# A change to a kernel

A Trainium2 kernel in Tile for eight cores. Each change is traced through the code before it is run; then its result is given, and at the end why.

## The inputs

From the reference program:

~~~python
kernel_name = 'mk_cond_seq_d2_seqx_r2_c563f6'
~~~

The reference program's inputs, by name, type and shape, before any split over the cores:

~~~text
x: bfloat16 [8, 512, 512]
cond_2048: bfloat16 [8, 1024]
mask_BxSx1_fk1: bfloat16 [8, 512, 1]
mask_BxS_ff1: bfloat16 [8, 512]
L0_cond_ln_w: bfloat16 [512]
L0_cond_ln_b: bfloat16 [512]
L0_cond_Wq: bfloat16 [512, 512]
L0_cond_bq: bfloat16 [512]
L0_cond_Wk: bfloat16 [512, 512]
L0_cond_bk: bfloat16 [512]
L0_cond_Wv: bfloat16 [512, 512]
L0_cond_bv: bfloat16 [512]
L0_cond_W_emb: bfloat16 [1024, 1024]
L0_cond_b_emb: bfloat16 [1024]
L0_cond_ln2_w: bfloat16 [512]
L0_cond_ln2_b: bfloat16 [512]
L0_cond_W_out: bfloat16 [512, 512]
L0_cond_b_out: bfloat16 [512]
L1_cond_norm_w: bfloat16 [512]
L1_cond_norm_b: bfloat16 [512]
L1_cond_q_w: bfloat16 [512, 512]
L1_cond_q_b: bfloat16 [512]
L1_cond_k_w: bfloat16 [512, 512]
L1_cond_k_b: bfloat16 [512]
L1_cond_v_w: bfloat16 [512, 512]
L1_cond_v_b: bfloat16 [512]
L1_cond_emb_w: bfloat16 [1024, 1024]
L1_cond_emb_b: bfloat16 [1024]
L1_cond_sb_norm_w: bfloat16 [512]
L1_cond_sb_norm_b: bfloat16 [512]
L1_cond_out_w: bfloat16 [512, 512]
L1_cond_out_b: bfloat16 [512]
~~~

## The kernel

This version passes the check below.

~~~python
from concourse import bass, mybir
from concourse.libnrt import PhysicalAddress, get_dma_mask_from_physical, logical_to_physical_core_id
BF = mybir.dt.bfloat16
F32 = mybir.dt.float32
ALU = mybir.AluOpType
ACTF = mybir.ActivationFunctionType
AX = mybir.AxisListType
P = 128
T = 512
D = 512
NT = 4
EPS = 1e-5
def input_shard_spec():
    b = ("core_a", "core_b", "hbm")
    return {
        "x": (b, None, None),
        "cond_2048": (b, None),
        "mask_BxSx1_fk1": (b, None, None),
        "mask_BxS_ff1": (b, None),
    }
SAFE_LO, SAFE_HI = 1e-30, 1e30
SAFE_SCORE2 = 3600.0
def kernel(tc, ins, outs):
    nc = tc.nc
    out = outs[0]
    V, S, G, PE = nc.vector, nc.scalar, nc.gpsimd, nc.tensor
    branch_engines = [mybir.EngineType.PE, mybir.EngineType.DVE, mybir.EngineType.Activation]
    import contextlib
    with contextlib.ExitStack() as ctx:
        cst = ctx.enter_context(tc.sbuf_pool(name="cst", bufs=1))
        wp = ctx.enter_context(tc.sbuf_pool(name="wp", bufs=1))
        act = ctx.enter_context(tc.sbuf_pool(name="act", bufs=1))
        rot = ctx.enter_context(tc.sbuf_pool(name="rot", bufs=2))
        fbk = ctx.enter_context(tc.sbuf_pool(name="fbk", bufs=1))
        psA = ctx.enter_context(tc.psum_pool(name="psA", bufs=2))
        psB = ctx.enter_context(tc.psum_pool(name="psB", bufs=4))
        def bank(dt=F32):
            if dt == F32:
                return psB.tile([P, 512], F32, name="bk", tag="bk")
            return psB.tile([P, 1024], BF, name="bkh", tag="bk")
        x_sb = act.tile([P, NT, D], BF, name="x_sb")
        xd = ins["x"][0].rearrange("(t p) d -> p t d", p=P)
        for t in range(NT):
            nc.sync.dma_start(out=x_sb[:, t, :], in_=xd[:, t, :])
        where = {}
        def load_rows(rows, names, eng, pos):
            p0 = 0
            for name in names:
                v = ins[name]
                if name == "mask_BxSx1_fk1":
                    v = v[0].rearrange("s o -> (s o)")
                elif len(v.shape) == 2:
                    v = v[0]
                r = v.shape[0] // P
                eng.dma_start(out=rows[p0:p0 + r, :], in_=v.rearrange("(r p) -> r p", p=P))
                where[name] = (pos + p0, r)
                p0 += r
            return p0
        rowsA = cst.tile([16, P], BF, name="rowsA")
        rowsB = cst.tile([64, P], BF, name="rowsB")
        NA = load_rows(rowsA, ["L0_cond_ln_w", "L0_cond_ln_b", "mask_BxSx1_fk1", "L0_cond_bq"], nc.scalar, 0)
        def load_w(name, eng, pieces=2, tag=None):
            w = wp.tile([P, 4, D], BF, name="w_" + name, tag=tag or name)
            src = ins[name].rearrange("(c p) d -> p c d", p=P)
            step = 4 // pieces
            for i in range(pieces):
                eng.dma_start(out=w[:, i * step:(i + 1) * step, :], in_=src[:, i * step:(i + 1) * step, :])
            return w
        def load_bc(ap, name, eng):
            t_ = cst.tile([P, D], BF, name=name)
            eng.dma_start(out=t_[:], in_=ap.to_broadcast([P, D]))
            return t_
        wk0 = load_w("L0_cond_Wk", nc.sync)
        m0bc = load_bc(ins["mask_BxSx1_fk1"].rearrange("o s q -> o (s q)"), "m0bc", nc.sync)
        wv0 = load_w("L0_cond_Wv", nc.sync, 1)
        bv0 = load_bc(ins["L0_cond_bv"].rearrange("(o d) -> o d", o=1), "bv0", nc.sync)
        wq0 = load_w("L0_cond_Wq", nc.sync, 1)
        bo0 = load_bc(ins["L0_cond_b_out"].rearrange("(o d) -> o d", o=1), "bo0", nc.sync)
        m1bc = load_bc(ins["mask_BxS_ff1"][:, :], "m1bc", nc.sync)
        bv1 = load_bc(ins["L1_cond_v_b"].rearrange("(o d) -> o d", o=1), "bv1", nc.sync)
        NB = load_rows(rowsB, ["mask_BxS_ff1", "cond_2048", "L0_cond_ln2_w", "L0_cond_ln2_b", "L0_cond_b_emb",
                               "L1_cond_norm_w", "L1_cond_norm_b", "L1_cond_q_b", "L1_cond_k_b",
                               "L1_cond_sb_norm_w", "L1_cond_sb_norm_b", "L1_cond_emb_b"], nc.sync, NA)
        def load_emb(name, eng):
            w = wp.tile([P, 8, 2 * D], BF, name="we_" + name)
            src = ins[name].rearrange("(c p) d -> p c d", p=P)
            for i in range(4):
                eng.dma_start(out=w[:, 2 * i:2 * i + 2, :], in_=src[:, 2 * i:2 * i + 2, :])
            return w
        we0 = load_emb("L0_cond_W_emb", nc.sync)
        wo0 = load_w("L0_cond_W_out", nc.sync, 1)
        bq0r = cst.tile([1, D], BF, name="bq0r")
        nc.sync.dma_start(out=bq0r[:], in_=ins["L0_cond_bq"].rearrange("(o d) -> o d", o=1))
        we1 = load_emb("L1_cond_emb_w", nc.sync)
        wq1 = load_w("L1_cond_q_w", nc.sync, 1)
        wk1 = load_w("L1_cond_k_w", nc.sync, 1)
        wv1 = load_w("L1_cond_v_w", nc.sync, 1)
        bo1 = load_bc(ins["L1_cond_out_b"].rearrange("(o d) -> o d", o=1), "bo1", nc.sync)
        wo1 = load_w("L1_cond_out_w", nc.sync, 1, "L0_cond_Wk")
        region1 = tc.manual_schedule(engines={mybir.EngineType.PE, mybir.EngineType.Activation, mybir.EngineType.DVE,
                                              mybir.EngineType.Pool})
        ctx1 = contextlib.ExitStack()
        ctx1.enter_context(region1)
        warm = cst.tile([P, D], BF, name="warm")
        V.memset(warm[:], 0.0)
        mhalf = cst.tile([P, NT], F32, name="mhalf")
        V.memset(mhalf[:], -0.5)
        ones1 = cst.tile([1, P], BF, name="ones1")
        V.memset(ones1[:], 1.0)
        onesc = cst.tile([P, 1], BF, name="onesc")
        V.memset(onesc[:], 1.0)
        mean = cst.tile([P, P], BF, name="mean")
        V.memset(mean[:], 1.0 / P)
        tiny = cst.tile([P, 1], F32, name="tiny")
        S.activation(out=tiny[:], in_=mhalf[:, 0:1], func=ACTF.Exp)
        ident = cst.tile([P, P], BF, name="ident")
        G.memset(ident[:], 1.0)
        G.affine_select(out=ident[:], in_=ident[:], compare_op=ALU.is_equal, fill=0.0, base=0,
                        pattern=[[-1, P]], channel_multiplier=1)
        pair = cst.tile([P, 2], BF, name="pair")
        G.memset(pair[:], 0.0)
        for hh in range(2):
            G.memset(pair[64 * hh:64 * hh + 64, hh:hh + 1], 1.0)
        heads = cst.tile([P, 4], BF, name="heads")
        G.memset(heads[:], 0.0)
        for h in range(4):
            G.memset(heads[32 * h:32 * h + 32, h:h + 1], 1.0)
        att_bd = cst.tile([P, 4, P], BF, name="att_bd")
        V.memset(att_bd[:], 0.0)
        def keep_busy(n):
            wps = bank()
            for i in range(n):
                PE.matmul(wps[:], lhsT=warm[:, :P], rhs=warm[:], start=True, stop=True)
        keep_busy(13)
        colA = cst.tile([P, NA], F32, name="colA")
        colB = cst.tile([P, NB], F32, name="colB")
        def columns(rows, n, col):
            colp = bank(BF)
            PE.transpose(colp[:, :n], rows[:n, :], ident[:n, :n])
            S.activation(out=col[:], in_=colp[:, :n], func=ACTF.Copy)
        def cvs(name):
            a, r = where[name]
            return colA[:, a:a + r] if a < NA else colB[:, a - NA:a - NA + r]
        def cv(name, c):
            return cvs(name)[:, c:c + 1]
        class Norm:
            def __init__(self, src, z, tag, zsrc=None, chunks=1):
                self.src, self.z, self.tag, self.chunks = src, z, tag, chunks
                self.zsrc = src if zsrc is None else zsrc
                self.st = rot.tile([P, chunks, 6], F32, name="stt", tag="stt" + tag)
                join(self)
            def moments(self):
                for k in range(self.chunks):
                    self.chunk(k)
            def chunk(self, k):
                w = D // self.chunks
                V.bn_stats(out=self.st[:, k, :], in_=self.src[:, k * w:(k + 1) * w])
            def gathered(self):
                V.bn_aggr(out=self.mv, in_=self.st[:])
            def apply(self, cols=slice(0, D)):
                V.tensor_scalar(out=self.z[:, cols], in0=self.zsrc[:, cols], scalar1=self.mv[:, 0:1], scalar2=self.rs, op0=ALU.subtract, op1=ALU.mult)
        def join(*norms):
            n, tag = len(norms), norms[0].tag
            mv = rot.tile([P, n, 2], F32, name="mv", tag="mv%d" % n + tag)
            rs = rot.tile([P, n], F32, name="rs", tag="rs%d" % n + tag)
            for i, n_ in enumerate(norms):
                n_.all_mv, n_.all_rs = mv, rs
                n_.mv, n_.rs = mv[:, i, :], rs[:, i:i + 1]
        def rstd(norm):
            V.tensor_scalar(out=norm.all_rs[:], in0=norm.all_mv[:, :, 1], scalar1=EPS, scalar2=None, op0=ALU.add)
            G.tensor_tensor(out=norm.all_rs[:], in0=norm.all_rs[:], in1=mhalf[:, :norm.all_rs.shape[1]], op=ALU.pow)
        def stats(*norms):
            join(*norms)
            for f in (Norm.moments, Norm.gathered):
                for n_ in norms:
                    f(n_)
            rstd(norms[0])
        def turned(z, tiles):
            wd = P * len(tiles)
            tps = [bank(BF), bank(BF)]
            for i, t in enumerate(tiles):
                for c in range(4):
                    o = (c % 2) * wd + i * P
                    PE.transpose(tps[c // 2][:, o:o + P], z[:, t, c * P:(c + 1) * P], ident[:])
            return tps
        def transposed(z, w, b, dst, tiles, only_dve=False):
            wd = P * len(tiles)
            n0 = tiles[0] * P
            tps = turned(z, tiles)
            for c in (0, 2, 1, 3):
                src = tps[c // 2][:, (c % 2) * wd:(c % 2 + 1) * wd]
                d = dst[:, c, n0:n0 + wd]
                if c < 2 or only_dve:
                    V.tensor_scalar(out=d, in0=src, scalar1=w(c), scalar2=b(c), op0=ALU.mult, op1=ALU.add)
                else:
                    S.activation(out=d, in_=src, func=ACTF.Identity, scale=w(c), bias=b(c))
        def mask_weight(mbc, name, tag):
            mm = cst.tile([P, 1], F32, name="mm" + tag)
            V.tensor_reduce(out=mm[:], in_=mbc[:], axis=AX.X, op=ALU.max)
            em = cst.tile([P, NT], F32, name="em" + tag)
            V.tensor_scalar(out=em[:], in0=cvs(name), scalar1=mm[:], scalar2=1e6, op0=ALU.subtract, op1=ALU.mult)
            emb = cst.tile([P, NT], BF, name="embb" + tag)
            S.activation(out=emb[:], in_=em[:], func=ACTF.Exp)
            emv = cst.tile([P, NT], F32, name="emv" + tag)
            V.tensor_tensor(out=emv[:], in0=emb[:], in1=cvs(name), op=ALU.mult)
            return mm, emb, emv
        def value_bias(bv, emv, tag):
            bvm = act.tile([P, NT, D], BF, name="bvm" + tag, tag="bvm" + tag)
            for t in range(NT):
                G.tensor_tensor(out=bvm[:, t, :], in0=bv[:], in1=emv[:, t:t + 1].to_broadcast([P, D]), op=ALU.mult)
            return bvm
        def all_true(good, n, total, tag):
            rows = good.shape[0]
            fp = bank()
            PE.matmul(fp[0:1, :n], lhsT=onesc[:rows, :], rhs=good, start=True, stop=True)
            cnt = cst.tile([1, 1], F32, name="cnt" + tag)
            V.tensor_reduce(out=cnt[:], in_=fp[0:1, :n], axis=AX.X, op=ALU.add)
            flag = cst.tile([1, 1], mybir.dt.int32, name="flag" + tag)
            V.tensor_scalar(out=flag[:], in0=cnt[:], scalar1=total - 0.5, scalar2=None, op0=ALU.is_lt)
            return flag
        def unsafe(flag, label, engines=branch_engines):
            return tc.If(nc.values_load(flag[0:1, 0:1], engines=engines, min_val=0, max_val=1), label=label, preferred_fallthrough_block=False)
        def with_bias(src, bo, tag):
            xb = act.tile([P, NT - 1, D], BF, name="xb" + tag, tag="xb")
            for t in range(NT - 1):
                G.tensor_tensor(out=xb[:, t, :], in0=src[:, t, :], in1=bo[:], op=ALU.add)
            return xb
        z0 = act.tile([P, NT, D], BF, name="z0", tag="z")
        xnT = act.tile([P, 4, T], BF, name="xnT", tag="xnT")
        ek = act.tile([P, NT, D], BF, name="ek", tag="e1")
        vv = act.tile([P, NT, D], BF, name="vv", tag="e3")
        eqT = act.tile([P, 4, T], BF, name="eqT", tag="e2")
        sums = cst.tile([P, 36], F32, name="sums")
        rec = cst.tile([P, 36], F32, name="rec")
        y0 = act.tile([P, NT, D], BF, name="y0", tag="e4")
        lnw, lnb = (lambda c: cv("L0_cond_ln_w", c)), (lambda c: cv("L0_cond_ln_b", c))
        def key(t):
            kp = bank()
            for c in range(4):
                PE.matmul(kp[:], lhsT=xnT[:, c, t * P:(t + 1) * P], rhs=wk0[:, c, :], start=(c == 0), stop=(c == 3))
            S.activation(out=ek[:, t, :], in_=kp[:], func=ACTF.Exp)
        def query(j):
            qp = bank()
            for c in range(4):
                PE.matmul(qp[:], lhsT=wq0[:, c, j * P:(j + 1) * P], rhs=xnT[:, c, :], start=(c == 0), stop=(c == 3))
            S.activation(out=eqT[:, j, :], in_=qp[:], func=ACTF.Exp, bias=cv("L0_cond_bq", j))
        def value0(t):
            vp = bank()
            for c in range(4):
                PE.matmul(vp[:], lhsT=xnT[:, c, t * P:(t + 1) * P], rhs=wv0[:, c, :], start=(c == 0), stop=(c == 3))
            V.scalar_tensor_tensor(out=vv[:, t, :], in0=vp[:], scalar=emv0[:, t:t + 1], in1=bvm0[:, t, :], op0=ALU.mult, op1=ALU.add)
        n0 = [Norm(x_sb[:, t, :], z0[:, t, :], "a%d" % t) for t in range(NT)]
        join(n0[0], n0[1])
        join(n0[2], n0[3])
        n0[0].moments()
        n0[1].moments()
        n0[0].gathered()
        n0[1].gathered()
        rstd(n0[0])
        n0[2].moments()
        n0[0].apply()
        n0[1].apply()
        n0[3].moments()
        n0[2].gathered()
        n0[3].gathered()
        rstd(n0[2])
        columns(rowsA, NA, colA)
        transposed(z0, lnw, lnb, xnT, [0, 1])
        n0[2].apply()
        n0[3].apply()
        keep_busy(1)
        key(0)
        transposed(z0, lnw, lnb, xnT, [2, 3])
        mm0, em0, emv0 = mask_weight(m0bc, "mask_BxSx1_fk1", "0")
        bvm0 = value_bias(bv0, emv0, "0")
        key(1)
        key(2)
        key(3)
        value0(0)
        value0(1)
        sp = bank()
        for j in range(4):
            for t in range(NT):
                PE.matmul(sp[:, j:j + 1], lhsT=ek[:, t, j * P:(j + 1) * P], rhs=em0[:, t:t + 1], start=(t == 0), stop=(t == 3))
        V.tensor_copy(out=sums[:, 0:4], in_=sp[:, 0:4])
        V.reciprocal(out=rec[:, 0:4], in_=sums[:, 0:4])
        value0(2)
        value0(3)
        query(0)
        columns(rowsB, NB, colB)
        mm1, em1, emv1 = mask_weight(m1bc, "mask_BxS_ff1", "1")
        bvm1 = value_bias(bv1, emv1, "1")
        sig = cst.tile([P, 8], F32, name="sig")
        S.activation(out=sig[:], in_=cvs("cond_2048"), func=ACTF.Tanh, scale=0.5)
        V.tensor_scalar(out=sig[:], in0=sig[:], scalar1=1.0, scalar2=0.5, op0=ALU.add, op1=ALU.mult)
        silb = cst.tile([P, 8], BF, name="silb")
        V.tensor_tensor(out=silb[:], in0=sig[:], in1=cvs("cond_2048"), op=ALU.mult)
        query(1)
        def mix_k():
            ap_ = bank()
            for j in range(4):
                for t in range(NT):
                    PE.matmul(ap_[:, j * P:(j + 1) * P], lhsT=ek[:, t, j * P:(j + 1) * P], rhs=vv[:, t, j * P:(j + 1) * P],
                              start=(t == 0), stop=(t == 3))
            ap3 = ap_[:].rearrange("p (j l) -> p j l", j=4)
            for hh in range(2):
                sl = slice(64 * hh, 64 * hh + 64)
                V.tensor_tensor(out=att_bd[sl, :, sl], in0=ap3[sl, :, sl],
                                in1=rec[sl, 0:4].unsqueeze(2).to_broadcast([64, 4, 64]), op=ALU.mult)
        def mixed(t):
            yp = bank()
            for j in range(4):
                PE.matmul(yp[:, j * P:(j + 1) * P], lhsT=eqT[:, j, t * P:(t + 1) * P], rhs=att_bd[:, j, :], start=True, stop=True)
            V.tensor_tensor(out=y0[:, t, :].rearrange("p (h d) -> p h d", h=8), in0=yp[:].rearrange("p (h d) -> p h d", h=8),
                            in1=rec[:, 4 + 8 * t:12 + 8 * t].unsqueeze(2).to_broadcast([P, 8, 64]), op=ALU.mult)
        mix_k()
        query(2)
        query(3)
        va = act.tile([P, NT, 16, 33], BF, name="va")
        for t in range(NT):
            G.tensor_copy(out=va[:, t, :, 32:33], in_=em1[:, t:t + 1].unsqueeze(2).to_broadcast([P, 16, 1]))
        keep_busy(2)
        sq_ = bank()
        for j in range(4):
            for t in range(NT):
                o = t * 8 + 2 * j
                PE.matmul(sq_[:, o:o + 2], lhsT=eqT[:, j, t * P:(t + 1) * P], rhs=pair[:], start=True, stop=True)
        V.tensor_copy(out=sums[:, 4:36], in_=sq_[:, 0:32])
        good = cst.tile([P, 36], BF, name="good")
        low = cst.tile([P, 36], BF, name="low")
        V.reciprocal(out=rec[:, 4:36], in_=sums[:, 4:36])
        V.tensor_scalar(out=low[:], in0=sums[:], scalar1=SAFE_LO, scalar2=None, op0=ALU.is_gt)
        V.scalar_tensor_tensor(out=good[:], in0=sums[:], scalar=SAFE_HI, in1=low[:], op0=ALU.is_lt, op1=ALU.mult)
        mixed(0)
        flag0 = all_true(good[:], 36, 36.0 * P, "0")
        mixed(1)
        def condition_half(we, ep, js):
            for j in js:
                for c in range(8):
                    PE.matmul(ep[:, j:j + 1], lhsT=we[:, c, j * P:(j + 1) * P], rhs=silb[:, c:c + 1], start=(c == 0), stop=(c == 7))
        def condition(we, be, tag):
            ep = bank()
            condition_half(we, ep, range(8))
            e = cst.tile([P, 8], F32, name="e" + tag)
            return ep, e, be
        def style_begin(out, t, res, bo, cols):
            PE.matmul(out, lhsT=mean[:], rhs=bo[:, cols], start=True, stop=False)
            PE.matmul(out, lhsT=ident[:], rhs=res[:, t, cols], start=False, stop=False)
        opa = psA.tile([P, 1024], F32, name="opa", tag="st")
        opb = psA.tile([P, 1024], F32, name="opb", tag="st")
        halves = [slice(0, 512), slice(512, 1024)]
        op0 = [(opa, opb)[t // 2][:, halves[t % 2]] for t in range(NT)]
        for t in range(NT):
            style_begin(op0[t], t, x_sb, bo0, slice(0, D))
        with unsafe(flag0, "l0"):
            mb = fbk.tile([1, T], F32, name="mb", tag="f_s")
            V.tensor_scalar(out=mb[:], in0=m0bc[0:1, :], scalar1=mm0[0:1, :], scalar2=1e6, op0=ALU.subtract, op1=ALU.mult)
            mbhi = fbk.tile([1, T], BF, name="mbhi", tag="f_p")
            V.tensor_copy(out=mbhi[:], in_=mb[:])
            mblo = fbk.tile([1, T], BF, name="mblo", tag="f_q")
            V.tensor_tensor(out=mblo[:], in0=mb[:], in1=mbhi[:], op=ALU.subtract)
            fmax = fbk.tile([P, 8], F32, name="fmax", tag="f_max")
            for j in range(4):
                kp = bank()
                for c in range(4):
                    PE.matmul(kp[:], lhsT=wk0[:, c, j * P:(j + 1) * P], rhs=xnT[:, c, :], start=(c == 0), stop=False)
                PE.matmul(kp[:], lhsT=ones1[:], rhs=mbhi[:], start=False, stop=False)
                PE.matmul(kp[:], lhsT=ones1[:], rhs=mblo[:], start=False, stop=True)
                V.tensor_reduce(out=fmax[:, j:j + 1], in_=kp[:], axis=AX.X, op=ALU.max, negate=True)
                fe = fbk.tile([P, T], BF, name="fe", tag="f_e")
                S.activation(out=fe[:], in_=kp[:], func=ACTF.Exp, bias=fmax[:, j:j + 1], accum_out=sums[:, j:j + 1])
                tp = bank(BF)
                for t in range(NT):
                    PE.transpose(tp[:, t * P:(t + 1) * P], fe[:, t * P:(t + 1) * P], ident[:])
                V.tensor_copy(out=ek[:, :, j * P:(j + 1) * P], in_=tp[:, :512].rearrange("p (t d) -> p t d", t=4))
            for t in range(NT):
                qp = bank()
                for c in range(4):
                    PE.matmul(qp[:], lhsT=xnT[:, c, t * P:(t + 1) * P], rhs=wq0[:, c, :], start=(c == 0), stop=False)
                PE.matmul(qp[:], lhsT=ones1[:], rhs=bq0r[:], start=False, stop=True)
                q3 = qp[:].rearrange("p (h d) -> p h d", h=8)
                fm = fbk.tile([P, 8], F32, name="fm", tag="f_max")
                V.tensor_reduce(out=fm[:], in_=q3, axis=AX.X, op=ALU.max)
                fq = fbk.tile([P, D], F32, name="fq", tag="f_q")
                V.tensor_tensor(out=fq[:].rearrange("p (h d) -> p h d", h=8), in0=q3,
                                in1=fm[:].unsqueeze(2).to_broadcast([P, 8, 64]), op=ALU.subtract)
                fe = fbk.tile([P, D], BF, name="feq", tag="f_e")
                S.activation(out=fe[:], in_=fq[:], func=ACTF.Exp)
                V.tensor_reduce(out=sums[:, 4 + 8 * t:12 + 8 * t], in_=fe[:].rearrange("p (h d) -> p h d", h=8), axis=AX.X, op=ALU.add)
                tp = bank(BF)
                for j in range(4):
                    PE.transpose(tp[:, j * P:(j + 1) * P], fe[:, j * P:(j + 1) * P], ident[:])
                V.tensor_copy(out=eqT[:, :, t * P:(t + 1) * P], in_=tp[:, :512].rearrange("p (j n) -> p j n", j=4))
                vp = bank()
                for c in range(4):
                    PE.matmul(vp[:], lhsT=xnT[:, c, t * P:(t + 1) * P], rhs=wv0[:, c, :], start=(c == 0), stop=(c == 3))
                V.tensor_tensor(out=vv[:, t, :], in0=vp[:], in1=bv0[:], op=ALU.add)
                V.tensor_scalar(out=vv[:, t, :], in0=vv[:, t, :], scalar1=cv("mask_BxSx1_fk1", t), scalar2=None, op0=ALU.mult)
            V.reciprocal(out=rec[:], in_=sums[:])
            mix_k()
            mixed(0)
            mixed(1)
        def conditioned(ep_e, lw, lb, tag):
            ep, e, be = ep_e
            V.tensor_tensor(out=e[:], in0=ep[:, :8], in1=cvs(be), op=ALU.add)
            A = cst.tile([P, 4], F32, name="A" + tag)
            B = cst.tile([P, 4], F32, name="B" + tag)
            V.scalar_tensor_tensor(out=A[:], in0=e[:, 0:4], scalar=1.0, in1=cvs(lw), op0=ALU.add, op1=ALU.mult)
            V.scalar_tensor_tensor(out=B[:], in0=e[:, 0:4], scalar=1.0, in1=cvs(lb), op0=ALU.add, op1=ALU.mult)
            V.tensor_tensor(out=B[:], in0=B[:], in1=e[:, 4:8], op=ALU.add)
            return A, B
        class Stylize:
            def __init__(self, y, z, tiles, A, B, wo, res, dst, tag, halves=False):
                self.__dict__.update(y=y, z=z, tiles=tiles, A=A, B=B, wo=wo, res=res, dst=dst, tag=tag, halves=halves)
                self.w = len(tiles) * P
            def stats(self):
                self.nm = [Norm(self.y[:, t, :], self.z[:, t, :], self.tag + str(i)) for i, t in enumerate(self.tiles)]
                stats(*self.nm)
            def apply(self):
                for n_ in self.nm:
                    n_.apply()
            def turn(self):
                w, A, B = self.w, self.A, self.B
                self.sT = rot.tile([P, 4, w], BF, name="sT", tag="sT")
                tps = turned(self.z, self.tiles)
                tp = [tps[c // 2][:, (c % 2) * w:(c % 2 + 1) * w] for c in range(4)]
                if not self.halves:
                    for c in range(2 if w == P else 4):
                        S.activation(out=self.sT[:, c, :], in_=tp[c], func=ACTF.Silu, scale=A[:, c:c + 1], bias=B[:, c:c + 1])
                    if w > P:
                        return
                    u2 = rot.tile([P, 2, w], BF, name="u2", tag="u")
                    for c in range(2):
                        V.tensor_scalar(out=u2[:, c, :], in0=tp[2 + c], scalar1=A[:, 2 + c:3 + c], scalar2=B[:, 2 + c:3 + c], op0=ALU.mult, op1=ALU.add)
                    S.activation(out=self.sT[:, 2:4, :], in_=u2[:], func=ACTF.Silu)
                    return
                self.u = rot.tile([P, 4, w], BF, name="u", tag="u")
                for c in range(4):
                    V.tensor_scalar(out=self.u[:, c, :], in0=tp[c], scalar1=A[:, c:c + 1], scalar2=B[:, c:c + 1], op0=ALU.mult, op1=ALU.add)
            def gate(self):
                th = rot.tile([P, 4, self.w], BF, name="th", tag="th", bufs=1)
                S.activation(out=th[:], in_=self.u[:], func=ACTF.Tanh)
                V.scalar_tensor_tensor(out=self.sT[:], in0=th[:], scalar=1.0, in1=self.u[:], op0=ALU.add, op1=ALU.mult)
            def project(self, i, half):
                t = self.tiles[i]
                if half == 0:
                    self.op = bank()
                for c in (2 * half, 2 * half + 1):
                    PE.matmul(self.op[:], lhsT=self.sT[:, c, i * P:(i + 1) * P], rhs=self.wo[:, c, :], start=(c == 0), stop=(c == 3))
                if half == 1:
                    V.tensor_tensor(out=self.dst(t), in0=self.op[:], in1=self.res(t), op=ALU.add)
            def lay(self):
                self.op = bank()
                style_begin(self.op[:], self.tiles[0], x1, bo1, slice(0, D))
            def cover(self):
                self.finish(self.op[:], 0, slice(0, D))
            def uncover(self):
                S.activation(out=self.dst(self.tiles[0]), in_=self.op[:], func=ACTF.Copy)
            def finish(self, out, i, cols):
                for c in range(4):
                    PE.matmul(out, lhsT=self.sT[:, c, i * P:(i + 1) * P], rhs=self.wo[:, c, cols], start=False, stop=(c == 3))
        parts = {}
        def value(t, half):
            if half == 0:
                parts["v"] = bank()
            vp = parts["v"]
            for c in (2 * half, 2 * half + 1):
                PE.matmul(vp[:], lhsT=xnT1[:, c, t * P:(t + 1) * P], rhs=wv1[:, c, :], start=(c == 0), stop=(c == 3))
            if half == 1:
                V.scalar_tensor_tensor(out=va[:, t, :, 0:32], in0=vp[:].rearrange("p (h d) -> p h d", h=16), scalar=emv1[:, t:t + 1],
                                       in1=bvm1[:, t, :].rearrange("p (h d) -> p h d", h=16), op0=ALU.mult, op1=ALU.add)
        nrm = cst.tile([P, 3], BF, name="nrm")
        sqq = act.tile([P, 4, T], BF, name="sqq", tag="e1")
        sqk = act.tile([P, 4, T], BF, name="sqk", tag="e3")
        half_a, half_b, whole = slice(0, 256), slice(256, 512), slice(0, 512)
        def project_q(j, r, act=False):
            pp = bank()
            w = r.stop - r.start
            for c in range(4):
                PE.matmul(pp[:, :w], lhsT=wq1[:, c, j * P:(j + 1) * P], rhs=xnT1[:, c, r], start=(c == 0), stop=(c == 3))
            if act:
                S.activation(out=qT[:, j, r], in_=pp[:, :w], func=ACTF.Identity, bias=cv("L1_cond_q_b", j))
            else:
                V.tensor_scalar(out=qT[:, j, r], in0=pp[:, :w], scalar1=cv("L1_cond_q_b", j), scalar2=None, op0=ALU.add)
            if r.start:
                for h in range(4):
                    hr = slice(32 * h, 32 * h + 32)
                    V.tensor_copy(out=qM[hr, j, h, :], in_=qT[hr, j, r])
            G.tensor_tensor(out=sqq[:, j, r], in0=qT[:, j, r], in1=qT[:, j, r], op=ALU.mult)
        def project_k(j, r, act=False, cs=(0, 1, 2, 3)):
            if cs[0] == 0:
                parts["k"] = bank()
            pp = parts["k"]
            w = r.stop - r.start
            for c in cs:
                PE.matmul(pp[:, :w], lhsT=wk1[:, c, j * P:(j + 1) * P], rhs=xnT1[:, c, r], start=(c == 0), stop=(c == 3))
            if cs[-1] < 3:
                return
            if act:
                S.activation(out=kT[:, j, r], in_=pp[:, :w], func=ACTF.Identity, bias=cv("L1_cond_k_b", j))
            else:
                V.tensor_scalar(out=kT[:, j, r], in0=pp[:, :w], scalar1=cv("L1_cond_k_b", j), scalar2=None, op0=ALU.add)
            G.tensor_tensor(out=sqk[:, j, r], in0=kT[:, j, r], in1=kT[:, j, r], op=ALU.mult)
        def norms(i):
            np_ = bank()
            ts = (range(NT), range(2), range(2, NT))[i]
            n = 0
            for j in range(4):
                for t in ts:
                    PE.matmul(np_[:, n:n + 4], lhsT=(sqk, sqq, sqq)[i][:, j, t * P:(t + 1) * P], rhs=heads[:], start=True, stop=True)
                    n += 4
            V.tensor_reduce(out=nrm[:, i:i + 1], in_=np_[:, :n], axis=AX.X, op=ALU.max)
        def bound_rows(i):
            bp = bank()
            for o, c in enumerate((0, i)):
                PE.matmul(bp[0:1, o * P:(o + 1) * P], lhsT=nrm[:, c:c + 1], rhs=ident[:], start=True, stop=True)
            nm = cst.tile([1, 2], F32, name="nm%d" % i)
            V.tensor_reduce(out=nm[:], in_=bp[0:1, :2 * P].rearrange("o (i p) -> o i p", i=2), axis=AX.X, op=ALU.max)
            ok = cst.tile([1, 1], F32, name="ok%d" % i)
            V.tensor_scalar(out=ok[:], in0=nm[:, 0:1], scalar1=nm[:, 1:2], scalar2=SAFE_SCORE2, op0=ALU.mult, op1=ALU.is_lt)
            flag = cst.tile([1, 1], mybir.dt.int32, name="flag1%d" % i)
            V.tensor_scalar(out=flag[:], in0=ok[:], scalar1=0.5, scalar2=None, op0=ALU.is_lt)
            flag1.append(flag)
        x1 = act.tile([P, NT, D], BF, name="x1")
        z1 = act.tile([P, NT, D], BF, name="z1", tag="z")
        z2 = act.tile([P, NT, D], BF, name="z2", tag="z2")
        xnT1 = act.tile([P, 4, T], BF, name="xnT1", tag="xnT")
        kT = act.tile([P, 4, T], BF, name="kT", tag="e2")
        qM = act.tile([P, 4, 4, 256], BF, name="qM")
        for j in range(4):
            G.memset(qM[:, j, :, :], 0.0)
        qT = act.tile([P, 4, T], BF, name="qT")
        Ah1 = cst.tile([P, 4], F32, name="Ah1")
        Bh1 = cst.tile([P, 4], F32, name="Bh1")
        full1 = []
        def style_weights(e1):
            A1, B1 = conditioned(e1, "L1_cond_sb_norm_w", "L1_cond_sb_norm_b", "1")
            V.tensor_scalar(out=Ah1[:], in0=A1[:], scalar1=0.5, scalar2=None, op0=ALU.mult)
            V.tensor_scalar(out=Bh1[:], in0=B1[:], scalar1=0.5, scalar2=None, op0=ALU.mult)
            full1.extend((A1, B1))
        n1 = [Norm(y0[:, t, :], z1[:, t, :], "b%d" % t) for t in range(NT)]
        sa = Stylize(y0, z1, [0, 1], None, None, wo0, None, None, "b")
        sb = Stylize(y0, z1, [2, 3], None, None, wo0, None, None, "b")
        full = slice(0, D)
        n2 = [Norm(op0[t], z2[:, t, :], "c%d" % t, zsrc=None if t < 2 else x1[:, t, :]) for t in range(NT)]
        S.activation(out=tiny[:], in_=rec[:, 0:1], func=ACTF.Silu)
        stats(n1[0], n1[1])
        mixed(2)
        n1[0].apply()
        n1[1].apply()
        e0 = condition(we0, "L0_cond_b_emb", "0")
        A0, B0 = conditioned(e0, "L0_cond_ln2_w", "L0_cond_ln2_b", "0")
        sa.A = sb.A = A0
        sa.B = sb.B = B0
        mixed(3)
        keep_busy(1)
        sa.turn()
        keep_busy(4)
        stats(n1[2], n1[3])
        n1[2].apply()
        n1[3].apply()
        sa.finish(op0[0], 0, full)
        sa.finish(op0[1], 1, full)
        sb.turn()
        e1 = bank(), cst.tile([P, 8], F32, name="e1"), "L1_cond_emb_b"
        condition_half(we1, e1[0], range(3))
        stats(n2[0], n2[1])
        S.activation(out=tiny[:], in_=sb.sT[:, 3, 0:1], func=ACTF.Exp)
        n2[0].apply()
        n2[1].apply()
        for t in (0, 1):
            S.activation(out=x1[:, t, :], in_=op0[t], func=ACTF.Copy)
        sb.finish(op0[2], 0, full)
        sb.finish(op0[3], 1, full)
        lnw1, lnb1 = (lambda c: cv("L1_cond_norm_w", c)), (lambda c: cv("L1_cond_norm_b", c))
        transposed(z2, lnw1, lnb1, xnT1, [0, 1])
        condition_half(we1, e1[0], range(3, 8))
        stats(n2[2], n2[3])
        style_weights(e1)
        project_k(0, half_a, True)
        project_q(0, half_a, True)
        for t in (2, 3):
            S.activation(out=x1[:, t, :], in_=op0[t], func=ACTF.Copy)
        project_k(1, half_a, True)
        n2[2].apply()
        n2[3].apply()
        project_q(1, half_a)
        ctx1.close()
        y1 = act.tile([P, NT, D], BF, name="y1", tag="z2")
        z3 = act.tile([P, NT, D], BF, name="z3", tag="z")
        o_sb = act.tile([P, NT, D], BF, name="o_sb", tag="e4")
        recvs = [act.tile([P, 7, D], BF, name="recv%d" % t) for t in range(NT)]
        def attention_true_max(tiles):
            mb = fbk.tile([P, T], F32, name="mb1", tag="f_q")
            V.tensor_scalar(out=mb[:], in0=m1bc[:], scalar1=mm1[:], scalar2=1e6, op0=ALU.subtract, op1=ALU.mult)
            fv = act.tile([P, NT, D], BF, name="fv", tag="e3")
            mcol = cvs("mask_BxS_ff1")
            xt = xnT1[:].rearrange("p c (t n) -> p c t n", t=NT)
            hf = fbk.tile([P, 4], F32, name="hf", tag="f_h")
            V.tensor_copy(out=hf[:], in_=heads[:])
            def one(ap):
                return ap.rearrange("p o n -> p (o n)")
            with tc.For_i(0, NT, 1) as t:
                vp = bank()
                for c in range(4):
                    PE.matmul(vp[:], lhsT=one(xt[:, c, bass.ds(t, 1), :]), rhs=wv1[:, c, :], start=(c == 0), stop=(c == 3))
                V.tensor_tensor(out=vp[:], in0=vp[:], in1=bv1[:], op=ALU.add)
                V.tensor_scalar(out=one(fv[:, bass.ds(t, 1), :]), in0=vp[:], scalar1=mcol[:, bass.ds(t, 1)], scalar2=None, op0=ALU.mult)
            with tc.For_i(0, 4, 1) as g:
                kg = one(kT[:, bass.ds(g, 1), :])
                with tc.For_i(0, 4, 1) as h:
                    for t in tiles:
                        sp_ = bank()
                        qg = fbk.tile([P, P], BF, name="qg", tag="f_g")
                        V.tensor_scalar(out=qg[:], in0=one(qT[:, bass.ds(g, 1), t * P:(t + 1) * P]), scalar1=hf[:, bass.ds(h, 1)],
                                        scalar2=None, op0=ALU.mult)
                        PE.matmul(sp_[:], lhsT=qg[:], rhs=kg, start=True, stop=True)
                        fs = fbk.tile([P, T], F32, name="fs", tag="f_s")
                        V.tensor_tensor(out=fs[:], in0=sp_[:], in1=mb[:], op=ALU.add)
                        fm = fbk.tile([P, 2], F32, name="fm1", tag="f_max")
                        V.tensor_reduce(out=fm[:, 0:1], in_=fs[:], axis=AX.X, op=ALU.max, negate=True)
                        fe = fbk.tile([P, T], BF, name="fe1", tag="f_e")
                        S.activation(out=fe[:], in_=fs[:], func=ACTF.Exp, bias=fm[:, 0:1], accum_out=fm[:, 1:2])
                        tp = bank(BF)
                        for m in range(NT):
                            PE.transpose(tp[:, m * P:(m + 1) * P], fe[:, m * P:(m + 1) * P], ident[:])
                        fp = fbk.tile([P, T], BF, name="fp1", tag="f_p")
                        V.tensor_copy(out=fp[:], in_=tp[:, :512])
                        yp = bank()
                        def heads_of(ap):
                            ap = ap.rearrange("p (g h d) -> p g h d", g=4, h=4)[:, bass.ds(g, 1), bass.ds(h, 1), :]
                            return ap.rearrange("p o u d -> p (o u d)")
                        for m in range(NT):
                            PE.matmul(yp[:, 0:32], lhsT=fp[:, m * P:(m + 1) * P], rhs=heads_of(fv[:, m, :]), start=(m == 0), stop=(m == 3))
                        V.reciprocal(out=fm[:, 0:1], in_=fm[:, 1:2])
                        V.tensor_scalar(out=heads_of(y1[:, t, :]), in0=yp[:, 0:32], scalar1=fm[:, 0:1], scalar2=None, op0=ALU.mult)
        od = out.rearrange("b (t p) d -> p b t d", p=P)
        blocks = [[0, 1], [2], [3]]
        last = len(blocks) - 1
        nlast = Norm(y1[:, 3, :], z3[:, 3, :], "e", chunks=4)
        NARROW = ((1, 0), (1, 1), (2, 1), (2, 2))
        class Group:
            def __init__(self, bi, g):
                self.bi, self.g, self.tiles = bi, g, blocks[bi]
                self.n = len(self.tiles)
                self.pt = None
                self.narrow = (bi, g) in NARROW
            def alloc(self):
                if self.pt is None:
                    self.pt = rot.tile([P, 4, 4, self.n * P], BF, name="pt", tag="pt", bufs=3)
            def weights(self, m, h, i):
                return self.pt[:, h, m, i * P:(i + 1) * P] if self.n == 2 or self.narrow else self.pt[:, m, h, :]
            def values(self, h):
                if h == 0:
                    if (self.bi, self.g) == (last, 3):
                        hold = psA.tile([P, 1024], F32, name="hold", tag="st")
                        self.yp = hold[:, :132].rearrange("p (i h d) -> p i h d", i=1, h=4)
                    else:
                        self.yp = psB.tile([P, self.n, 4, 33], F32, name="yp", tag="bk")
                for i in range(self.n):
                    for m in range(4):
                        mm = PE.matmul(self.yp[:, i, h, :], lhsT=self.weights(m, h, i), rhs=va[:, m, self.g * 4 + h, :],
                                  start=(m == 0), stop=(m == 3))
                if h == 3 and (self.bi, self.g) != (last, 3):
                    self.normalize()
            def normalize(self):
                    rc = rot.tile([P, self.n, 4, 1], F32, name="rc", tag="rc")
                    V.reciprocal(out=rc[:], in_=self.yp[:, :, :, 32:33])
                    for i, t in enumerate(self.tiles):
                        V.tensor_tensor(out=y1[:, t, self.g * P:(self.g + 1) * P].rearrange("p (h d) -> p h d", h=4), in0=self.yp[:, i, :, 0:32],
                                        in1=rc[:, i, :, :].to_broadcast([P, 4, 32]), op=ALU.mult)
                    if self.bi == last:
                        nlast.chunk(self.g)
        class Step:
            def __init__(self, grp, k):
                self.grp, self.k = grp, k
            def scores(self):
                g = self.grp.g
                self.st = psA.tile([P, 1024], F32, name="st", tag="st")
                if self.grp.n == 2:
                    for i in range(2):
                        m = self.k // 2 * 2 + i
                        for o in range(2):
                            h = 2 * (self.k % 2) + o
                            hr = slice(32 * h, 32 * h + 32)
                            PE.matmul(self.st[:, 512 * o + 256 * i:512 * o + 256 * i + 256], lhsT=kT[hr, g, m * P:(m + 1) * P],
                                      rhs=qT[hr, g, 0:256], start=True, stop=True)
                elif self.grp.narrow:
                    n0 = self.grp.tiles[0] * P
                    for m in range(4):
                        for o in range(2):
                            h = 2 * self.k + o
                            hr = slice(32 * h, 32 * h + 32)
                            PE.matmul(self.st[:, 512 * o + P * m:512 * o + P * m + P], lhsT=kT[hr, g, m * P:(m + 1) * P],
                                      rhs=qT[hr, g, n0:n0 + P], start=True, stop=True)
                else:
                    n0 = self.grp.tiles[0] * P - 256
                    for i in range(2):
                        m = 2 * self.k + i
                        PE.matmul(self.st[:, 512 * i:512 * i + 512].rearrange("p (h n) -> p h n", h=4), lhsT=kT[:, g, m * P:(m + 1) * P],
                                  rhs=qM[:, g, :, n0:n0 + P], start=True, stop=True)
            def exp(self):
                self.grp.alloc()
                if self.grp.n == 2:
                    h, m = 2 * (self.k % 2), self.k // 2 * 2
                    out_ = self.grp.pt[:, h:h + 2, m:m + 2, :].rearrange("p h m n -> p h (m n)")
                    in__ = self.st[:].rearrange("p (h c) -> p h c", h=2)
                else:
                    out_ = self.grp.pt[:, 2 * self.k:2 * self.k + 2, :, :].rearrange("p m h n -> p (m h n)")
                    in__ = self.st[:]
                S.activation(out=out_, in_=in__, func=ACTF.Exp)
        groups = [[Group(bi, g) for g in range(4)] for bi in range(len(blocks))]
        order = [(0, g, k) for ks in ((0, 1), (2, 3)) for g in (0, 1) for k in ks]
        for bi in range(len(blocks)):
            for g in range(4):
                order += [(bi, g, k) for k in range(2 * len(blocks[bi])) if (bi, g, k) not in order]
        steps = [Step(groups[bi][g], k) for bi, g, k in order]
        done_at = {(bi, g): i for i, (bi, g, k) in enumerate(order)}
        NS = len(steps)
        fill = {k: [] for k in range(NS + 8)}
        flag1, xb1 = [], []
        def at(k, f, *args):
            fill[k].append((f, args))
        def values_all(grp):
            for h in range(4):
                grp.values(h)
        def branch(bi):
            with unsafe(flag1[min(bi, 1)], "l1_%d" % bi, mybir.ALL_ENGINES):
                attention_true_max(blocks[bi])
                if bi == last:
                    for k in range(3):
                        nlast.chunk(k)
                    gl = groups[last][3]
                    V.tensor_copy(out=gl.yp[:, 0, :, 0:32], in_=y1[:, 3, 3 * P:4 * P].rearrange("p (h d) -> p h d", h=4))
                    V.memset(gl.yp[:, 0, :, 32:33], 1.0)
        sty = [Stylize(y1, z3, tiles, full1[0] if bi == last else Ah1, full1[1] if bi == last else Bh1, wo1,
                       lambda t: xb1[0][:, t, :], lambda t: o_sb[:, t, :], "d%d" % bi, halves=bi < last)
               for bi, tiles in enumerate(blocks)]
        arrivals = [slice(1, 4, 2), slice(5, 8, 2), slice(2, 5, 2), slice(6, 7)]
        with tc.collective(replica_groups=[list(range(8))], shared_outs=[r[:] for r in recvs], sems=NT + len(arrivals) - 1) as cc:
            def gather(t):
                recv = recvs[t]
                groups_ = [list(range(8))[r] for r in arrivals] if t == NT - 1 else [list(range(1, 8))]
                for arm in tc.SwitchCoreId([mybir.EngineType.Pool, mybir.EngineType.SP]):
                    rank = arm.logical % 8
                    root = logical_to_physical_core_id(arm.logical - rank, arm.node_id_4, trn_type="TRN2")
                    if rank == 0:
                        masks = {r: get_dma_mask_from_physical(
                            logical_to_physical_core_id(arm.logical + r, arm.node_id_4, trn_type="TRN2"), root) for r in range(1, 8)}
                        if t == 0:
                            cc.wait_entry_barrier(synchronizes=[r[:] for r in recvs])
                        nc.sync.dma_start(out=od[:, 0, t, :], in_=o_sb[:, t, :])
                        for k, ranks in enumerate(groups_):
                            a, b, st = ranks[0], ranks[-1] + 1, ranks[-1] - ranks[0] if t == NT - 1 and len(ranks) > 1 else 1
                            cc.wait_inc(cc.sems[t + k], sum(bin(masks[r]).count("1") for r in ranks),
                                        acquire=[recv[:, r - 1, :] for r in ranks])
                            nc.sync.dma_start(out=od[:, a:b:st, t, :], in_=recv[:, a - 1:b - 1:st, :])
                    else:
                        pa = PhysicalAddress.from_phys(root)
                        mask = get_dma_mask_from_physical(arm.pa.phys, root)
                        cc.remote_dma(recv[:, rank - 1, :], o_sb[:, t, :], remote_sem=cc.sems[t + next(k for k, g in enumerate(groups_) if rank in g)], pid=pa.pnc,
                                      routing_id=pa.rid, dma_engine_mask=mask)
            lo, hi = (0, 1), (2, 3)
            at(0, value, 0, 0)
            at(0, value, 0, 1)
            at(1, project_k, 0, half_b)
            at(1, value, 1, 0)
            at(2, value, 1, 1)
            at(3, project_k, 1, half_b)
            at(4, project_k, 2, whole, False, lo)
            at(4, project_k, 2, whole, False, hi)
            at(5, project_q, 2, half_a)
            at(5, value, 2, 0)
            at(6, value, 2, 1)
            at(6, project_k, 3, whole, False, lo)
            at(7, project_k, 3, whole, False, hi)
            at(7, value, 3, 0)
            at(8, value, 3, 1)
            at(8, project_q, 3, half_a)
            for j, k in enumerate((12, 13, 15, 17)):
                at(k, project_q, j, half_b)
            at(10, norms, 0)
            at(11, norms, 1)
            at(12, bound_rows, 1)
            at(21, norms, 2)
            at(22, bound_rows, 2)
            at(10, lambda: xb1.append(with_bias(x1, bo1, "1")))
            for gs in groups:
                for grp in gs:
                    k = done_at[(grp.bi, grp.g)]
                    for h in range(4):
                        if grp.n == 2 and grp.g < 2:
                            at((9, 10 + h // 2)[grp.g], grp.values, h)
                        elif grp.n == 2 and grp.g == 2:
                            at(12 + h // 2, grp.values, h)
                        elif (grp.bi, grp.g) == (last, 3):
                            at(k, grp.values, h)
                        else:
                            at(k - (1 if grp.n == 2 else 0) + h // 2, grp.values, h)
            for bi in range(last):
                k = done_at[(bi, 3)] + (1 if len(blocks[bi]) == 2 else 2)
                fill[k][:0] = [(branch, (bi,)), (sty[bi].stats, ())]
                at(k + 1, sty[bi].apply)
                if len(blocks[bi]) == 2:
                    at(k + 4, sty[bi].turn)
                    at(k + 7, sty[bi].gate)
                    at(k + 8, sty[bi].project, 0, 0)
                    at(k + 8, sty[bi].project, 0, 1)
                    at(k + 8, gather, 0)
                    at(k + 10, sty[bi].project, 1, 0)
                    at(k + 11, sty[bi].project, 1, 1)
                    at(k + 11, gather, 1)
                else:
                    at(k + 2, sty[bi].turn)
                    at(k + 4, sty[bi].gate)
                    at(k + 4, sty[bi].lay)
                    at(k + 5, sty[bi].cover)
                    at(k + 6, sty[bi].uncover)
                    at(k + 6, gather, 2)
            with tc.manual_schedule(engines={mybir.EngineType.PE, mybir.EngineType.Activation, mybir.EngineType.DVE, mybir.EngineType.Pool}):
                steps[0].scores()
                steps[1].scores()
                transposed(z2, lnw1, lnb1, xnT1, [2, 3], True)
                spare = (18, 19, 20, 21, 22, 23, 28, 29)
                for k in range(NS):
                    steps[k].exp()
                    if k in spare:
                        keep_busy(1)
                    if k + 2 < NS:
                        steps[k + 2].scores()
                    for f, args in fill[k]:
                        f(*args)
                for k in range(NS, NS + 8):
                    for f, args in fill[k]:
                        f(*args)
                branch(last)
                groups[last][3].normalize()
                S.activation(out=tiny[:], in_=groups[last][3].pt[:, 3, 3, 0:1], func=ACTF.Silu)
                nlast.gathered()
                rstd(nlast)
                cols = [slice(0, 256), slice(256, 512)]
                ops = [bank() for _ in cols]
                for op, cl in zip(ops, cols):
                    style_begin(op[:, :256], 3, x1, bo1, cl)
                keep_busy(4)
                for cl in cols:
                    nlast.apply(cl)
                sty[last].turn()
                for c in range(4):
                    for op, cl in zip(ops, cols):
                        PE.matmul(op[:, :256], lhsT=sty[last].sT[:, c, :], rhs=wo1[:, c, cl], start=False, stop=(c == 3))
                V.tensor_copy(out=o_sb[:, 3, cols[0]], in_=ops[0][:, :256])
                S.activation(out=o_sb[:, 3, cols[1]], in_=ops[1][:, :256], func=ACTF.Copy)
                gather(3)
~~~

## The check

Each version is built for the chip and then run in the instruction-level simulator with its race detector on. The run must end, and the outputs must be finite and agree with the reference within bounds. A version can fail by a data race, a semaphore race, a deadlock, NaN or inf, wrong values, a read of memory that it has not written, or a refusal by the build. The simulator fills memory that was never written with NaN and refuses most reads of bytes that still belong to an earlier tile. Tile gives a tile its slot at its first write; tiles of one tag take their slots in the order in which the code first writes them, while other ready work may be reordered; a deadlock over slots is found when the kernel is built.

## Change 1, to the kernel above

~~~diff
--- before.py
+++ after.py
@@ -469,6 +469,7 @@
             if half == 1:
                 V.scalar_tensor_tensor(out=va[:, t, :, 0:32], in0=vp[:].rearrange("p (h d) -> p h d", h=16), scalar=emv1[:, t:t + 1],
                                        in1=bvm1[:, t, :].rearrange("p (h d) -> p h d", h=16), op0=ALU.mult, op1=ALU.add)
+        NARROW = ((1, 0), (1, 1), (2, 1), (2, 2))
         nrm = cst.tile([P, 3], BF, name="nrm")
         sqq = act.tile([P, 4, T], BF, name="sqq", tag="e1")
         sqk = act.tile([P, 4, T], BF, name="sqk", tag="e3")
@@ -482,10 +483,12 @@
                 S.activation(out=qT[:, j, r], in_=pp[:, :w], func=ACTF.Identity, bias=cv("L1_cond_q_b", j))
             else:
                 V.tensor_scalar(out=qT[:, j, r], in0=pp[:, :w], scalar1=cv("L1_cond_q_b", j), scalar2=None, op0=ALU.add)
-            if r.start:
+            wide = [t for t in (2, 3) if (t - 1, j) not in NARROW]
+            if r.start and wide:
+                a, b = wide[0] * P, wide[-1] * P + P
                 for h in range(4):
                     hr = slice(32 * h, 32 * h + 32)
-                    V.tensor_copy(out=qM[hr, j, h, :], in_=qT[hr, j, r])
+                    V.tensor_copy(out=qM[hr, j, h, a - 256:b - 256], in_=qT[hr, j, a:b])
             G.tensor_tensor(out=sqq[:, j, r], in0=qT[:, j, r], in1=qT[:, j, r], op=ALU.mult)
         def project_k(j, r, act=False, cs=(0, 1, 2, 3)):
             if cs[0] == 0:
@@ -638,7 +641,6 @@
         blocks = [[0, 1], [2], [3]]
         last = len(blocks) - 1
         nlast = Norm(y1[:, 3, :], z3[:, 3, :], "e", chunks=4)
-        NARROW = ((1, 0), (1, 1), (2, 1), (2, 2))
         class Group:
             def __init__(self, bi, g):
                 self.bi, self.g, self.tiles = bi, g, blocks[bi]
@@ -777,7 +779,7 @@
             at(7, value, 3, 0)
             at(8, value, 3, 1)
             at(8, project_q, 3, half_a)
-            for j, k in enumerate((12, 13, 15, 17)):
+            for j, k in enumerate((12, 13, 15, 18)):
                 at(k, project_q, j, half_b)
             at(10, norms, 0)
             at(11, norms, 1)
@@ -805,14 +807,14 @@
                     at(k + 4, sty[bi].turn)
                     at(k + 7, sty[bi].gate)
                     at(k + 8, sty[bi].project, 0, 0)
-                    at(k + 8, sty[bi].project, 0, 1)
-                    at(k + 8, gather, 0)
+                    at(k + 9, sty[bi].project, 0, 1)
+                    at(k + 9, gather, 0)
                     at(k + 10, sty[bi].project, 1, 0)
                     at(k + 11, sty[bi].project, 1, 1)
                     at(k + 11, gather, 1)
                 else:
                     at(k + 2, sty[bi].turn)
-                    at(k + 4, sty[bi].gate)
+                    at(k + 5, sty[bi].gate)
                     at(k + 4, sty[bi].lay)
                     at(k + 5, sty[bi].cover)
                     at(k + 6, sty[bi].uncover)
@@ -824,10 +826,10 @@
                 spare = (18, 19, 20, 21, 22, 23, 28, 29)
                 for k in range(NS):
                     steps[k].exp()
+                    if k + 2 < NS:
+                        steps[k + 2].scores()
                     if k in spare:
                         keep_busy(1)
-                    if k + 2 < NS:
-                        steps[k + 2].scores()
                     for f, args in fill[k]:
                         f(*args)
                 for k in range(NS, NS + 8):
~~~

### Trace

1. The hunks in order.
 - `NARROW` moves up, before `project_q`; it is the same tuple.
 - `project_q`: the qM copy is limited to the columns of tiles in `wide`, and skipped if `wide` is empty (qM, qT; DVE).
 - The old `NARROW` line goes.
 - `project_q(3, half_b)` moves from slot 17 to 18 (tag "bk", qT, qM, sqq).
 - Block 0: `project(0, 1)` and `gather(0)` move from k+8 to k+9 (tag "bk", o_sb, cc.sems[0]).
 - Block 1: `gate` moves from k+4 to k+5 (th, u, sT).
 - Main loop: `keep_busy(1)` now follows `steps[k + 2].scores()` (tags "bk" and "st").

2. The step numbers. `order` opens with groups 0 and 1 of block 0 in steps 0 to 7; group 2 has 8-11 and group 3 has 12-15. Block 1 has 16,17 / 18,19 / 20,21 / 22,23. Block 2 has 24,25 / 26,27 / 28,29 / 30,31. NS = 32. `scores` of step s is issued in trip s-2, before that trip's fill.

3. Is `NARROW` bound when first needed? `project_q(0, half_a, True)` runs inside region 1, after the new line. `Group.__init__` reads the same local of `kernel`. Both find it. With `half_a`, `r.start` is 0 and no copy is made, as before.

4. Which qM columns are written now? `wide = [t for t in (2, 3) if (t - 1, j) not in NARROW]`.
 - j=0: (1,0) is narrow, (2,0) is not. wide=[3], a=384, b=512, qM columns 128:256.
 - j=1: both are narrow, so no copy.
 - j=2: wide=[2], columns 0:128.
 - j=3: wide=[2,3], columns 0:256.

 Who reads qM? Only the last arm of `scores`, at `n0 = self.grp.tiles[0] * P - 256`. Groups (1,2) and (1,3) read 0:128; groups (2,0) and (2,3) read 128:256. Those four pieces are exactly what is copied. The off-head rows still hold zeros from `G.memset(qM[:, j, :, :], 0.0)`. Source and destination shapes are [32,128] or [32,256], both on partitions `hr`, and the source columns were just written by the `tensor_scalar` over 256:512. The narrow groups read qT alone. No uncopied column has a reader, so a stale zero block is excluded.

5. Does slot 18 for j=3 come before every use? Step 22 is scored in trip 20, after fill 18. `norms(2)` in fill 21 reads `sqq[:, 3, 256:512]`, which Pool writes in 18. `bound_rows(2)` in 22 appends flag1[1], and `branch(1)` uses it in 25. `branch(0)` in fill 16 reads qT only for tiles 0 and 1, columns 0:256, which `half_a` filled by slot 8. Banks in fill 18: yp of (1,0) is open since 17, wps of keep_busy is done, and `pp` is one more, so at most three of four.

6. Block 0 styling, with k = 15+1 = 16: stats 16, apply 17, turn 20, gate 23, `project(0,0)` 24, `project(0,1)` 25, `project(1,0)` 26, `project(1,1)` 27. `self.op` for i=0 now stays open from fill 24 into 25. What lies between? Block 1 has k = 23+2 = 25, and `fill[k][:0] = [(branch, (bi,)), (sty[bi].stats, ())]` puts `branch(1)` at the front of fill 25. So fill 25 is: branch(1), stats, values of (2,0) h0 and h1, `project(0,1)`, `gather(0)`. The accumulator is half summed across the whole conditional block.

7. Could the banks run out there? psB has four slots of tag "bk". Inside the branch, `vp` opens and closes in its own loop; then for the one tile [2], `sp_`, `tp` and `yp` open. With op held, three slots remain. Each of the three can have its own, and `vp` is finished before them. yp of (1,3) was normalized in fill 24, before op's later half. At most four are needed, even without early release.

8. Would a fixed rotation make the fourth tile after op wait for op? That would close a cycle, since op's release comes after the branch. The tail of the kernel answers: `ops` takes two banks and holds them; `keep_busy(4)` takes the third; `sty[last].turn()` takes two in `turned`. The fifth must take the slot wps has left while ops[0] is still open for its matmuls. A strict ring would already deadlock there, so a slot is taken from those that are free. Hence op does not block `yp` of the branch.

9. Can the branch spoil op's partial sum? The Trainium skill's PSUM page says a `first_mm` matmul clears written-bits only over its own 2 KiB bank, in the quadrants it writes. op is [P,512] F32, a full bank, and the branch's matmuls and transposes target other live tiles, so other banks. The c=2 matmul with start=False therefore still adds to c=0 and 1. The branch writes y1 for tile 2, fv, and fbk tiles; it does not write sT or wo1. The result in op is preserved whichever way the flag goes.

10. After the branch in fill 25: yp of (2,0) opens, making two with op. `project(0,1)` then ends the sum, and DVE writes o_sb[:, 0, :] from op and xb1. `gather(0)` follows in the same fill, so its source has been written in code order. Fill 26 assigns a new `self.op` only after the first is finished. `gather(0)` still precedes `gather(1)` in 27 and `gather(2)` in 31 on every rank, and the sems are indexed by t, not by slot. The entry barrier remains in the t == 0 arm, which runs first.

11. Block 1's gate at 30. `cover` is also in slot 30: does gate come first? The `at` calls run turn, gate, lay, cover; fill[30] receives gate before cover. Thus `V.scalar_tensor_tensor(out=self.sT[:]...)` is written before `finish` reads sT. `lay` in 29 uses only mean, ident, bo1 and x1. `th` has one buffer, last used in 23. The sT of block 1 was requested in 27, and its two-slot tag still holds: block 0's last read is `project(1,1)` in 27, and the third sT comes after the loop. `uncover` in 31 reads a finished sum.

12. keep_busy after scores. `scores(k+2)` takes the "st" slot freed by `exp(k)`, which is issued first in the trip. wps needs one "bk" slot; at 18 to 23 at most a yp is open, at 28 yp of (2,1), and at 29 none. In 29, `lay` and yp of (2,2) come after wps. Nothing reads wps and `warm` is written at the start, so the swap alters only PE order. No cycle forms.

13. Weighing. The riskiest new access is op's accumulation held open over `branch(1)`. It closes on the bank count of at most four, together with the tail's five-tile use of four slots. The reduced qM copies match their readers column for column, and gate precedes cover by the order of `at` calls. No fault was found on any schedule; the forecast is that the version passes, with a small remainder for slot handling inside the conditional loops.

Verdict before the run: it passes the check (chance of passing: 86 in 100).

### Result

The version deadlocked.

~~~text
concourse.bass_interp.DeadlockException: Deadlock detected!
Tile bk_1863 (needed by I-1845, BassTileConditionalBlock from kernel.py::730) is waiting for a slot of tag 'bk' (without tag= or offset=, a tile's tag is its name) of pool 'psB' (bufs=4); only 1 of that tag's slots is held (by bk_1818), but this control-flow block can't start until as many are free as its body uses.
If the tiles on a line above must be live at the same time, raise bufs= for their tag or give some of them another tag.
Core 0, ins I-1923, InstBNStats from kernel.py::157 deadlocked waiting for instruction I-1917, InstTensorScalarPtr from kernel.py::639 to complete in instruction I-1923
Core 0, ins I-1923, InstBNStats from kernel.py::157 deadlocked waiting for instruction I-1845, BassTileConditionalBlock from kernel.py::730 to start in instruction I-1923
Core 0, ins I-1924, InstBNStatsAggregate from kernel.py::159 deadlocked waiting for instruction I-1923, InstBNStats from kernel.py::157 to complete in instruction I-1924
Core 0, ins I-1925, InstTensorScalarPtr from kernel.py::170 deadlocked waiting for instruction I-1924, InstBNStatsAggregate from kernel.py::159 to complete in instruction I-1925
Core 0, ins I-1926, InstTensorTensor from kernel.py::171 deadlocked waiting for instruction I-1925, InstTensorScalarPtr from kernel.py::170 to complete in instruction I-1926
Core 0, ins I-1926, InstTensorTensor from kernel.py::171 deadlocked waiting for instruction I-1845, BassTileConditionalBlock from kernel.py::730 to start in instruction I-1926
Core 0, ins I-1928, InstMatmult from kernel.py::664 deadlocked waiting for instruction I-1845, BassTileConditionalBlock from kernel.py::730 to start in instruction I-1928
Core 0, ins I-1928, InstMatmult from kernel.py::664 deadlocked waiting for instruction I-1864, InstMatmult from kernel.py::609 to start in instruction I-1928
[cut]
~~~

## Trying a fix

The conditional block at kernel.py::730 cannot start: its body needs more free "bk" slots of psB than exist while bk_1818 holds one. As bufs=4 and one slot is held, only three are free, so the body must claim all four before it starts. The holder is likely `self.op`: fill 24 opens it in `project(0, 0)`, and the change moved `project(0, 1)`, whose `V.tensor_tensor` is its only reader, to k + 9 = 25. There `fill[k][:0]` puts `branch(1)` first. The block waits for op and op's reader stands behind the block. Step 7 shared the slots as single tiles. A repair must keep both halves on one side of the branch; moving `project(0, 0)` to k + 9 keeps the change's delay. No other "bk" tile spans a branch. The message is cut.

~~~diff
--- before.py
+++ after.py
@@ -807,5 +807,5 @@
                     at(k + 4, sty[bi].turn)
                     at(k + 7, sty[bi].gate)
-                    at(k + 8, sty[bi].project, 0, 0)
+                    at(k + 9, sty[bi].project, 0, 0)
                     at(k + 9, sty[bi].project, 0, 1)
                     at(k + 9, gather, 0)
~~~

At `branch(1)` the tile `yp` of (1,3) is normalized in 24 and op opens only after the branch, so all four slots are free. Afterwards fill 25 holds `yp` of (2,0) and op, two of four. The matmuls still read block 0's sT before its reuse, and `gather(0)` follows its source. Branches 16 and last have no open "bk" tile either. The remaining risk is a fault in the later collective part that the deadlock hid; it looks small. Chance of passing: 91 in 100.

The patched version passed the check.

The run confirms the cure on the simulator, not on a chip: op opens only after the block. Given up is the split of op's two halves over fills 24 and 25. The cause's "A repair must keep both halves on one side of the branch" is too strong, since the message also offers "another tag". By the code, `project(0, 1)` back at k + 8 would mend it too; no run tested that.

## Why change 1 failed

The message's own rule decides: this control-flow block starts only when as many slots are free as its body uses. For `[2]`, `attention_true_max` makes four bank tiles, `vp`, `sp_`, `tp` and `yp`, so no bank tile may be open there. In the kernel before the change both halves stood in fill 24, so op was read and free before `branch(1)` in fill 25.

On a chip. The build stops while the instructions are being ordered, so no program exists and nothing reaches a chip.

The trace in hindsight. Step 7 went wrong. With op open over `branch(1)`, as step 6 had found, it wrote "Each of the three can have its own, and `vp` is finished before them." This lets `vp` hand its slot on inside the block, and assumes without checking that the block's tiles take slots one at a time. Counting the `bank()` calls of `attention_true_max([2])` gives four; with op that is five against `bufs=4`.

Step 8 argues from the tail that slots are taken from the free ones. That concerns tiles outside any block and says nothing of a block that must have its whole need free at its start. Its "Hence op does not block `yp` of the branch" is false, and so are step 13's "at most four" and "No fault was found on any schedule".

The order `project(0,0)`, `branch(1)`, `project(0,1)` shows it in the print; the patched version has the branch first and both halves after it. Steps 4, 5, 11 and 12 hold on recount.

To carry over. When a move leaves a tile open across a control-flow block such as `tc.If` under a manual order, count the tiles of that tag which the body uses, up to `bufs`, add the slots that other tiles hold at its start, and compare with `bufs`. The limit is needed because tiles can share slots inside a body: `branch(0)` makes seven bank tiles and starts with four slots.
